# A change to a kernel

A Trainium2 kernel in raw Bass. Each change is traced through the code before it is run; then its result is given, and at the end why.

## The inputs

From the reference program:

~~~python
kernel_name = 'mk_adj_preln_d1_adj_r2_cc79fe'
_drawn_inputs = setup_inputs
def setup_inputs(seed: int=0):
    np.random.seed(seed)
    _w = jnp.asarray
    def _rec_inputs():
        import jax
        import jax.numpy as jnp
        _gk = jax.random.key(seed)
        x = -0.0002928 + 1 * jax.random.normal(jax.random.fold_in(_gk, 1), (64, 128, 128), jnp.float32)
        _a = jax.random.bernoulli(jax.random.fold_in(_gk, 2), 0.0625, (64, 128, 128))
        adj = _a.astype(jnp.int32)
        return (x, adj)
    x, adj = _rec_inputs()
    def _L0_gnn_setup():
        import jax, jax.numpy as jnp
        import numpy as np
        OUT = 128
        NUM_LAYERS = 3
        def _gru_cell(inp, h, w_ih, w_hh, b_ih, b_hh):
            gi = inp @ w_ih.T + b_ih
            gh = h @ w_hh.T + b_hh
            i_r, i_z, i_n = jnp.split(gi, 3, axis=-1)
            h_r, h_z, h_n = jnp.split(gh, 3, axis=-1)
            r = jax.nn.sigmoid(i_r + h_r)
            z = jax.nn.sigmoid(i_z + h_z)
            n = jnp.tanh(i_n + r * h_n)
            return (1.0 - z) * n + z * h
        key = jax.random.key(seed)
        ks = jax.random.split(key, 8)
        B, N, D = (32, 256, 128)
        x = jax.random.normal(ks[0], (B, N, D), dtype=jnp.float32)
        adj = jax.random.randint(ks[1], (B, N, N), 0, 2, dtype=jnp.int32)
        s = 1.0 / np.sqrt(OUT)
        weight = jax.random.uniform(ks[2], (NUM_LAYERS, OUT, OUT), jnp.float32, -s, s)
        w_ih = jax.random.uniform(ks[3], (3 * OUT, OUT), jnp.float32, -s, s)
        w_hh = jax.random.uniform(ks[4], (3 * OUT, OUT), jnp.float32, -s, s)
        b_ih = jax.random.uniform(ks[5], (3 * OUT,), jnp.float32, -s, s)
        b_hh = jax.random.uniform(ks[6], (3 * OUT,), jnp.float32, -s, s)
        return {'x': x, 'adj': adj, 'weight': weight, 'w_ih': w_ih, 'w_hh': w_hh, 'b_ih': b_ih, 'b_hh': b_hh}
    _L0_gnn_all = _L0_gnn_setup()
    _L0_gnn_in = {k: v for k, v in _L0_gnn_all.items() if k in ('weight', 'w_ih', 'w_hh', 'b_ih', 'b_hh')}
    del _L0_gnn_all
    return {'x': x, 'adj': adj, 'L0_gnn_weight': _L0_gnn_in['weight'], 'L0_gnn_w_ih': _L0_gnn_in['w_ih'], 'L0_gnn_w_hh': _L0_gnn_in['w_hh'], 'L0_gnn_b_ih': _L0_gnn_in['b_ih'], 'L0_gnn_b_hh': _L0_gnn_in['b_hh']}
def setup_inputs(seed=0):
    import zlib
    import numpy as np
    out = dict(_drawn_inputs(seed))
    spreads = {}
    factors = {}
    for name, (base, spread) in spreads.items():
        noise = np.random.default_rng([zlib.crc32(name.encode()), seed]).standard_normal(out[name].shape)
        drawn = base * np.exp(spread * noise) if base else spread * noise
        out[name] = jnp.asarray(drawn.astype(out[name].dtype))
    for name, factor in factors.items():
        out[name] = (out[name] * factor).astype(out[name].dtype)
    return out
~~~

## The kernel

This version passes the check below.

~~~python
from contextlib import ExitStack
import concourse.bass as bass
from concourse import mybir
def gnn_residual_kernel(nc, x, adj, weight, w_ih, w_hh, b_ih, b_hh, out):
    f32, f32r, i32 = mybir.dt.float32, mybir.dt.float32r, mybir.dt.int32
    ALU = mybir.AluOpType
    ACT = mybir.ActivationFunctionType
    B, N, D = x.shape
    L = weight.shape[0]
    P = 128
    assert N == P and D == P and L == 3
    PER = 4
    COLS = PER * N
    GROUPS = B // PER
    EPS = 1e-5
    order = []
    for i in range(GROUPS + L - 1):
        order += [(l, i - l) for l in range(L) if 0 <= i - l < GROUPS]
    STEPS = len(order)
    at = {s: n for n, s in enumerate(order)}
    def transpose_slot(n):
        l, g = order[n]
        return max(n - 2, 0) if l == 0 else at[(l - 1, g)] + 2
    def aggregate_slot(n):
        return max(transpose_slot(n), n - 1)
    FIRST = 3 * L + 2
    PERIOD = 2 * L
    ROUNDS = (STEPS - 7 - FIRST) // PERIOD
    AFTER = FIRST + ROUNDS * PERIOD
    LAST = STEPS + 2
    x_v = x.rearrange("b n d -> n b d")
    adj_v = adj.rearrange("b s t -> s b t")
    out_v = out.rearrange("b n d -> n b d")
    ctx = ExitStack()
    with ctx:
        def sb(name, shape, dt=f32):
            return ctx.enter_context(nc.sbuf_tensor(name, shape, dt))
        def sem(name):
            return ctx.enter_context(nc.semaphore(name))
        def layer_sems(name):
            return [sem(f"{name}_{l}") for l in range(L)]
        x_all = sb("x_all", [P, B * D])
        mask_all = sb("mask_all", [P, B * N], f32r)
        adj_raw = [sb(f"adj_raw{p}", [P, PER, N], i32) for p in range(2)]
        out_rows = [sb(f"out_rows{p}", [P, PER, D]) for p in range(2)]
        ident = sb("ident", [P, P])
        w_nat = sb("w_nat", [P, L, P])
        wih_nat = sb("wih_nat", [P, 3, P])
        whh_nat = sb("whh_nat", [P, 3, P])
        wT = sb("wT", [P, L, P])
        wihT = sb("wihT", [P, 3 * P])
        v_hi = [sb(f"v_hi{l}", [P, 3 * P], f32r) for l in range(L)]
        v_lo = [sb(f"v_lo{l}", [P, 3 * P], f32r) for l in range(L)]
        whh_hi = sb("whh_hi", [P, 3 * P], f32r)
        whh_lo = sb("whh_lo", [P, 3 * P], f32r)
        bi = sb("bi", [P, 3])
        bh = sb("bh", [P, 3])
        b_rz = sb("b_rz", [P, 2])
        half_power = sb("half_power", [P, PER])
        stats = [sb(f"stats{p}", [P, PER, 6]) for p in range(2)]
        mean_var = [sb(f"mean_var{p}", [P, PER, 2]) for p in range(2)]
        var_eps = [sb(f"var_eps{p}", [P, PER]) for p in range(2)]
        rstd = [sb(f"rstd{p}", [P, PER]) for p in range(2)]
        normed = sb("normed", [P, COLS])
        relu_nat = [sb(f"relu_nat{p}", [P, COLS]) for p in range(2)]
        nat_hi = [sb(f"nat_hi{l}", [P, COLS], f32r) for l in range(L)]
        nat_lo = [sb(f"nat_lo{l}", [P, COLS], f32r) for l in range(L)]
        g_hi = [sb(f"g_hi{l}", [P, COLS], f32r) for l in range(L)]
        g_lo = [sb(f"g_lo{l}", [P, COLS], f32r) for l in range(L)]
        h = [[sb(f"h{l}_{p}", [P, COLS]) for p in range(2)] for l in range(L + 1)]
        h_hi = [[sb(f"h_hi{l}_{p}", [P, COLS], f32r) for p in range(2)] for l in range(L)]
        h_lo = [[sb(f"h_lo{l}_{p}", [P, COLS], f32r) for p in range(2)] for l in range(L)]
        r_sb = [sb(f"r{l}", [P, COLS]) for l in range(L)]
        z_sb = [sb(f"z{l}", [P, COLS]) for l in range(L)]
        rh = [sb(f"rh{l}", [P, COLS]) for l in range(L)]
        n_sb = [sb(f"n{l}", [P, COLS]) for l in range(L)]
        zd = [sb(f"zd{l}", [P, COLS]) for l in range(L)]
        def bank(name):
            return ctx.enter_context(nc.psum_tensor(name, [P, COLS], f32))
        ps_t, ps_out, ps_g, ps_hn = bank("ps_t"), bank("ps_out"), bank("ps_g"), bank("ps_hn")
        ps_r, ps_in, ps_z, ps_w = bank("ps_r"), bank("ps_in"), bank("ps_z"), bank("ps_w")
        ps_whhT, ps_wihT, ps_wT, ps_v = ps_hn, ps_r, ps_in, [ps_z, ps_w, ps_out]
        x_loaded = [sem(f"x_loaded{p}") for p in range(2)]
        adj_loaded = [sem(f"adj_loaded{p}") for p in range(2)]
        stored = [sem(f"stored{p}") for p in range(2)]
        w_loaded, wih_loaded, whh_loaded, b_loaded = sem("w_loaded"), sem("wih_loaded"), sem("whh_loaded"), sem("b_loaded")
        ident_zero, ident_ready, power_ready = sem("ident_zero"), sem("ident_ready"), sem("power_ready")
        wT_made, wihT_made, whhT_made, v_made = sem("wT_made"), sem("wihT_made"), sem("whhT_made"), sem("v_made")
        wT_ready, wihT_ready, bias_ready = sem("wT_ready"), sem("wihT_ready"), sem("bias_ready")
        weights_hi, weights_lo = sem("weights_hi"), sem("weights_lo")
        bn_done, stats_done, var_done, rstd_done = sem("bn_done"), sem("stats_done"), sem("var_done"), sem("rstd_done")
        normed_done, relu_done, mask_done, h0_done = sem("normed_done"), sem("relu_done"), sem("mask_done"), sem("h0_done")
        transposed = layer_sems("transposed")
        nat_hi_done, nat_lo_done = layer_sems("nat_hi_done"), layer_sems("nat_lo_done")
        h_hi_done, h_lo_done = layer_sems("h_hi_done"), layer_sems("h_lo_done")
        aggregated = layer_sems("aggregated")
        g_hi_done, g_lo_done = layer_sems("g_hi_done"), layer_sems("g_lo_done")
        hn_made, r_made, in_made, z_made = (layer_sems(s) for s in ("hn_made", "r_made", "in_made", "z_made"))
        r_done, z_done, rh_done, pre_done = (layer_sems(s) for s in ("r_done", "z_done", "rh_done", "pre_done"))
        n_done, diff_done, zd_done, h_done = (layer_sems(s) for s in ("n_done", "diff_done", "zd_done", "h_done"))
        out_transposed, out_ready = sem("out_transposed"), sem("out_ready")
        class Step:
            def __init__(self, n, it):
                self.n, self.l, self.g0 = n, *order[n]
                self.it = it
                self.g = self.g0 + 2 * it
                self.parity = self.g0 % 2
                self.pair = self.g0 // 2 + it
                self.in_loop = not isinstance(it, int)
            def before(self):
                return Step(self.n - 1, self.it) if self.n else None
        def steps_in(slot_of, s, it):
            return [Step(n, it) for n in range(max(s - 3, 0), min(s + 6, STEPS)) if slot_of(n) == s]
        transpose_order = sorted(range(STEPS), key=lambda n: (transpose_slot(n), n))
        def transposed_before(st):
            i = transpose_order.index(st.n)
            return Step(transpose_order[i - 1], st.it) if i else None
        def first_steps(s, it, lead, done):
            n = s + lead
            return [Step(n, it)] if n < STEPS and order[n][0] == 0 and order[n][1] >= done else []
        def run_slots(eng, slot):
            for s in range(FIRST):
                slot(s, 0)
            with eng.Fori(0, ROUNDS) as it:
                for s in range(FIRST, FIRST + PERIOD):
                    slot(s, it)
            for s in range(AFTER, LAST):
                slot(s, 0)
        def gates(s, it):
            return [Step(s, it)] if 0 <= s < STEPS else []
        EARLY = [Step(at[(0, g)], 0) for g in range(3)]
        block = ctx.enter_context(nc.Block())
        @block.sync
        def _(sp):
            def load(g, p):
                sp.dma_start(x_all[:, bass.ts(g, COLS)].rearrange("n (b d) -> n b d", d=D),
                             x_v[:, bass.ts(g, PER), :]).then_inc(x_loaded[p], 16)
                sp.dma_start(adj_raw[p][:, :, :], adj_v[:, bass.ts(g, PER), :]).then_inc(adj_loaded[p], 16)
            def load_after(g, p):
                sp.wait_ge(stats_done, g + 1)
                sp.wait_ge(mask_done, g + 1)
                load(g + 2, p)
            def store(g, p):
                sp.wait_ge(out_ready, g + 1)
                sp.dma_start(out_v[:, bass.ts(g, PER), :], out_rows[p][:, :, :]).then_inc(stored[p], 16)
            STORES_BEHIND = 4
            for p in range(2):
                load(p, p)
            for g in range(STORES_BEHIND):
                load_after(g, g % 2)
            with sp.Fori(0, (GROUPS - 2 - STORES_BEHIND) // 2) as it:
                for p in range(2):
                    load_after(2 * it + (STORES_BEHIND + p), p)
                    store(2 * it + p, p)
            for g in range(GROUPS - 2 - STORES_BEHIND, GROUPS):
                store(g, g % 2)
            for p in range(2):
                sp.wait_ge(stored[p], 16 * (GROUPS // 2))
        @block.gpsimd
        def _(pool):
            pool.memset(ident[:, :], 0.0).then_inc(ident_zero, 1)
            pool.memset(half_power[:, :], -0.5).then_inc(power_ready, 1)
            pool.wait_ge(ident_zero, 1)
            pool.affine_select(out=ident[:, :], in_=ident[:, :], compare_op=ALU.not_equal, fill=1.0, base=0,
                               pattern=[[-1, P]], channel_multiplier=1).then_inc(ident_ready, 1)
            pool.wait_ge(power_ready, 1)
            def inverse_deviation(st):
                pool.wait_ge(var_done, st.g + 1)
                pool.tensor_tensor(rstd[st.parity][:, :], var_eps[st.parity][:, :], half_power[:, :], ALU.pow) \
                    .then_inc(rstd_done, 1)
            def first_nat_lo(st):
                pool.wait_ge(nat_hi_done[0], st.g + 1)
                if st.g0 or st.in_loop:
                    pool.wait_ge(aggregated[0], st.g)
                pool.tensor_tensor(nat_lo[0][:, :], relu_nat[st.parity][:, :], nat_hi[0][:, :].bitcast(f32),
                                   ALU.subtract).then_inc(nat_lo_done[0], 1)
            def difference(st):
                pool.wait_ge(n_done[st.l], st.g + 1)
                if st.l == 0:
                    pool.wait_ge(h0_done, st.g + 1)
                if st.g0 or st.in_loop:
                    pool.wait_ge(h_done[st.l], st.g)
                pool.tensor_tensor(zd[st.l][:, :], h[st.l][st.parity][:, :], n_sb[st.l][:, :], ALU.subtract) \
                    .then_inc(diff_done[st.l], 1)
            def update(st):
                pool.wait_ge(z_done[st.l], st.g + 1)
                pool.wait_ge(diff_done[st.l], st.g + 1)
                pool.tensor_tensor(zd[st.l][:, :], z_sb[st.l][:, :], zd[st.l][:, :], ALU.mult) \
                    .then_inc(zd_done[st.l], 1)
            def state_lo(st):
                pool.wait_ge(h_hi_done[st.l + 1], st.g + 1)
                pool.tensor_tensor(h_lo[st.l + 1][st.parity][:, :], h[st.l + 1][st.parity][:, :],
                                   h_hi[st.l + 1][st.parity][:, :].bitcast(f32), ALU.subtract) \
                    .then_inc(h_lo_done[st.l + 1], 1)
            def slot(s, it):
                if s == 0:
                    for st in EARLY[:2]:
                        inverse_deviation(st)
                        first_nat_lo(st)
                    inverse_deviation(EARLY[2])
                for st in gates(s - 1, it):
                    difference(st)
                    update(st)
                for st in gates(s - 2, it):
                    if st.l < L - 1:
                        state_lo(st)
                for st in first_steps(s, it, 4, 3):
                    inverse_deviation(st)
                for st in first_steps(s, it, 3, 2):
                    first_nat_lo(st)
            run_slots(pool, slot)
        @block.scalar
        def _(act):
            act.dma_start(w_nat[:, :, :], weight.rearrange("l d e -> d l e")).then_inc(w_loaded, 16)
            act.dma_start(wih_nat[:, :, :], w_ih.rearrange("(c p) e -> p c e", p=P)).then_inc(wih_loaded, 16)
            act.dma_start(whh_nat[:, :, :], w_hh.rearrange("(c p) e -> p c e", p=P)).then_inc(whh_loaded, 16)
            with nc.allow_non_contiguous_dma(reason="two columns of biases"):
                act.dma_start(bi[:, :], b_ih.rearrange("(c p) -> p c", p=P)).then_inc(b_loaded, 16)
                act.dma_start(bh[:, :], b_hh.rearrange("(c p) -> p c", p=P)).then_inc(b_loaded, 16)
            act.wait_ge(wT_made, 1)
            act.copy(wT[:, :, :].rearrange("p l d -> p (l d)"), ps_wT[:, 0:L * P]).then_inc(wT_ready, 1)
            act.wait_ge(whhT_made, 1)
            act.copy(whh_hi[:, :], ps_whhT[:, 0:3 * P]).then_inc(weights_hi, 1)
            for l in range(L):
                act.wait_ge(v_made, l + 1)
                act.copy(v_hi[l][:, :], ps_v[l][:, 0:3 * P]).then_inc(weights_hi, 1)
            def first_nat_hi(st):
                act.wait_ge(relu_done, st.g + 1)
                if st.g0 or st.in_loop:
                    act.wait_ge(aggregated[0], st.g)
                act.copy(nat_hi[0][:, :], relu_nat[st.parity][:, :]).then_inc(nat_hi_done[0], 1)
            def transposed_hi(st):
                act.wait_ge(transposed[st.l], st.g + 1)
                if st.l == 0:
                    if st.g0 >= 2 or st.in_loop:
                        act.wait_ge(z_made[0], st.g - 1)
                        act.wait_ge(diff_done[0], st.g - 1)
                    act.copy(h_hi[0][st.parity][:, :], ps_t[:, :]).then_inc(h_hi_done[0], 1)
                    act.copy(h[0][st.parity][:, :], ps_t[:, :]).then_inc(h0_done, 1)
                else:
                    if st.g0 or st.in_loop:
                        act.wait_ge(aggregated[st.l], st.g)
                    act.copy(nat_hi[st.l][:, :], ps_t[:, :]).then_inc(nat_hi_done[st.l], 1)
            def aggregate_hi(st):
                act.wait_ge(aggregated[st.l], st.g + 1)
                if st.g0 or st.in_loop:
                    act.wait_ge(z_made[st.l], st.g)
                act.copy(g_hi[st.l][:, :], ps_g[:, :]).then_inc(g_hi_done[st.l], 1)
            def reset_gate(st):
                act.wait_ge(r_made[st.l], st.g + 1)
                if st.g0 or st.in_loop:
                    act.wait_ge(rh_done[st.l], st.g)
                act.activation(r_sb[st.l][:, :], ps_r[:, :], ACT.Sigmoid, bias=b_rz[:, 0:1]).then_inc(r_done[st.l], 1)
            def update_gate(st):
                act.wait_ge(z_made[st.l], st.g + 1)
                if st.g0 or st.in_loop:
                    act.wait_ge(zd_done[st.l], st.g)
                act.activation(z_sb[st.l][:, :], ps_z[:, :], ACT.Sigmoid, bias=b_rz[:, 1:2]).then_inc(z_done[st.l], 1)
            def candidate(st):
                act.wait_ge(pre_done[st.l], st.g + 1)
                if st.g0 or st.in_loop:
                    act.wait_ge(h_done[st.l], st.g)
                act.activation(n_sb[st.l][:, :], rh[st.l][:, :], ACT.Tanh, bias=bi[:, 2:3]).then_inc(n_done[st.l], 1)
            def state_hi(st):
                act.wait_ge(h_done[st.l], st.g + 1)
                if st.g0 >= 2 or st.in_loop:
                    act.wait_ge(z_made[st.l + 1], st.g - 1)
                act.copy(h_hi[st.l + 1][st.parity][:, :], h[st.l + 1][st.parity][:, :]).then_inc(h_hi_done[st.l + 1], 1)
            def slot(s, it):
                if s == 0:
                    for st in EARLY[:2]:
                        first_nat_hi(st)
                    act.wait_ge(bias_ready, 1)
                for st in gates(s - 1, it):
                    update_gate(st)
                for st in steps_in(transpose_slot, s, it):
                    transposed_hi(st)
                own = [st for st in steps_in(aggregate_slot, s, it) if st.n == s]
                for st in own:
                    aggregate_hi(st)
                for st in gates(s, it):
                    reset_gate(st)
                for st in gates(s - 1, it):
                    if st.l < L - 1:
                        state_hi(st)
                for st in steps_in(aggregate_slot, s, it):
                    if st.n > s:
                        aggregate_hi(st)
                for st in gates(s, it):
                    candidate(st)
                for st in first_steps(s, it, 3, 2):
                    first_nat_hi(st)
            run_slots(act, slot)
        @block.vector
        def _(dve):
            def mask_and_statistics(st):
                dve.wait_ge(x_loaded[st.parity], 16 * (st.pair + 1))
                for b in range(PER):
                    ins = dve.bn_stats(stats[st.parity][:, b, :], x_all[:, bass.ds(st.g * COLS + b * D, D)])
                ins.then_inc(bn_done, 1)
                dve.wait_ge(adj_loaded[st.parity], 16 * (st.pair + 1))
                dve.wait_ge(bn_done, st.g + 1)
                dve.tensor_scalar(mask_all[:, bass.ts(st.g, COLS)],
                                  adj_raw[st.parity][:, :, :].rearrange("s b t -> s (b t)"),
                                  0, None, ALU.not_equal).then_inc(mask_done, 1)
                for b in range(PER):
                    ins = dve.bn_aggr(mean_var[st.parity][:, b, :], stats[st.parity][:, b, :])
                ins.then_inc(stats_done, 1)
                dve.wait_ge(stats_done, st.g + 1)
                dve.tensor_scalar(var_eps[st.parity][:, :], mean_var[st.parity][:, :, 1], EPS, None, ALU.add) \
                    .then_inc(var_done, 1)
            def normalise(st):
                dve.wait_ge(rstd_done, st.g + 1)
                for b in range(PER):
                    ins = dve.tensor_scalar(normed[:, b * D:(b + 1) * D], x_all[:, bass.ds(st.g * COLS + b * D, D)],
                                            mean_var[st.parity][:, b, 0:1], rstd[st.parity][:, b:b + 1],
                                            ALU.subtract, ALU.mult)
                ins.then_inc(normed_done, 1)
                dve.wait_ge(normed_done, st.g + 1)
                if st.g0 >= 2 or st.in_loop:
                    dve.wait_ge(nat_lo_done[0], st.g - 1)
                    dve.wait_ge(transposed[0], st.g - 1)
                dve.tensor_scalar(relu_nat[st.parity][:, :], normed[:, :], 0.0, None, ALU.max).then_inc(relu_done, 1)
            def transposed_lo(st):
                if st.l == 0:
                    dve.wait_ge(h0_done, st.g + 1)
                    dve.tensor_tensor(h_lo[0][st.parity][:, :], ps_t[:, :], h_hi[0][st.parity][:, :].bitcast(f32),
                                      ALU.subtract).then_inc(h_lo_done[0], 1)
                else:
                    dve.wait_ge(nat_hi_done[st.l], st.g + 1)
                    dve.tensor_tensor(nat_lo[st.l][:, :], ps_t[:, :], nat_hi[st.l][:, :].bitcast(f32),
                                      ALU.subtract).then_inc(nat_lo_done[st.l], 1)
            def aggregate_lo(st):
                dve.wait_ge(g_hi_done[st.l], st.g + 1)
                dve.tensor_tensor(g_lo[st.l][:, :], ps_g[:, :], g_hi[st.l][:, :].bitcast(f32), ALU.subtract) \
                    .then_inc(g_lo_done[st.l], 1)
            def reset_product(st):
                dve.wait_ge(hn_made[st.l], st.g + 1)
                dve.wait_ge(r_done[st.l], st.g + 1)
                if st.g0 or st.in_loop:
                    dve.wait_ge(n_done[st.l], st.g)
                dve.scalar_tensor_tensor(out=rh[st.l][:, :], in0=ps_hn[:, :], scalar=bh[:, 2:3], in1=r_sb[st.l][:, :],
                                         op0=ALU.add, op1=ALU.mult).then_inc(rh_done[st.l], 1)
            def candidate_input(st):
                dve.wait_ge(in_made[st.l], st.g + 1)
                dve.wait_ge(rh_done[st.l], st.g + 1)
                dve.tensor_tensor(rh[st.l][:, :], ps_in[:, :], rh[st.l][:, :], ALU.add).then_inc(pre_done[st.l], 1)
            def new_state(st):
                dve.wait_ge(zd_done[st.l], st.g + 1)
                dve.tensor_tensor(h[st.l + 1][st.parity][:, :], n_sb[st.l][:, :], zd[st.l][:, :], ALU.add) \
                    .then_inc(h_done[st.l], 1)
            def residual(st):
                dve.wait_ge(out_transposed, st.g + 1)
                if st.g0 >= 2 or st.in_loop:
                    dve.wait_ge(stored[st.parity], 16 * st.pair)
                dve.tensor_tensor(out_rows[st.parity][:, :, :].rearrange("n b d -> n (b d)"), ps_out[:, :],
                                  x_all[:, bass.ts(st.g, COLS)], ALU.add).then_inc(out_ready, 1)
            mask_and_statistics(EARLY[0])
            normalise(EARLY[0])
            dve.wait_ge(wihT_made, 1)
            dve.tensor_copy(wihT[:, :], ps_wihT[:, 0:3 * P]).then_inc(wihT_ready, 1)
            dve.wait_ge(weights_hi, 1)
            dve.tensor_tensor(whh_lo[:, :], ps_whhT[:, 0:3 * P], whh_hi[:, :].bitcast(f32), ALU.subtract) \
                .then_inc(weights_lo, 1)
            dve.wait_ge(b_loaded, 32)
            dve.tensor_tensor(b_rz[:, :], bi[:, 0:2], bh[:, 0:2], ALU.add).then_inc(bias_ready, 1)
            for l in range(L):
                dve.wait_ge(weights_hi, l + 2)
                dve.tensor_tensor(v_lo[l][:, :], ps_v[l][:, 0:3 * P], v_hi[l][:, :].bitcast(f32), ALU.subtract) \
                    .then_inc(weights_lo, 1)
            def slot(s, it):
                if s == 0:
                    for st in EARLY[1:]:
                        mask_and_statistics(st)
                        normalise(st)
                for st in steps_in(transpose_slot, s, it):
                    transposed_lo(st)
                for st in steps_in(aggregate_slot, s, it):
                    if st.n == s:
                        aggregate_lo(st)
                for st in first_steps(s, it, 4, 3):
                    mask_and_statistics(st)
                for st in first_steps(s, it, 3, 3):
                    normalise(st)
                for st in gates(s - 1, it):
                    new_state(st)
                for st in gates(s, it):
                    reset_product(st)
                    candidate_input(st)
                for st in steps_in(aggregate_slot, s, it):
                    if st.n > s:
                        aggregate_lo(st)
                for st in gates(s - 2, it):
                    if st.l == L - 1:
                        residual(st)
            run_slots(dve, slot)
        @block.tensor
        def _(pe):
            def transpose4(dst, src):
                for b in range(PER):
                    ins = pe.transpose(dst[:, b * P:(b + 1) * P], src[:, b * P:(b + 1) * P], ident[:, :])
                return ins
            def transpose_state(st):
                if st.l == 0:
                    src = relu_nat[st.parity]
                    pe.wait_ge(relu_done, st.g + 1)
                else:
                    src = h[st.l][st.parity]
                    pe.wait_ge(h_done[st.l - 1], st.g + 1)
                last = transposed_before(st)
                if last and last.l == 0:
                    pe.wait_ge(h_lo_done[0], last.g + 1)
                elif last:
                    pe.wait_ge(nat_lo_done[last.l], last.g + 1)
                transpose4(ps_t, src).then_inc(transposed[st.l], 1)
            def transpose_out(st):
                pe.wait_ge(h_done[L - 1], st.g + 1)
                if st.g0 or st.in_loop:
                    pe.wait_ge(out_ready, st.g)
                transpose4(ps_out, h[L][st.parity]).then_inc(out_transposed, 1)
            def aggregate(st):
                pe.wait_ge(nat_hi_done[st.l], st.g + 1)
                pe.wait_ge(nat_lo_done[st.l], st.g + 1)
                if st.l == 0:
                    pe.wait_ge(mask_done, st.g + 1)
                last = st.before()
                if last:
                    pe.wait_ge(g_lo_done[last.l], last.g + 1)
                for b in range(PER):
                    cols = slice(b * P, (b + 1) * P)
                    mask = mask_all[:, bass.ds(st.g * COLS + b * N, N)]
                    pe.matmul(ps_g[:, cols], nat_hi[st.l][:, cols], mask, start=True, stop=False)
                    ins = pe.matmul(ps_g[:, cols], nat_lo[st.l][:, cols], mask, start=False, stop=True)
                ins.then_inc(aggregated[st.l], 1)
            def product(ps, w_hi, w_lo, gate, a_hi, a_lo, start, stop):
                cols = slice(gate * P, (gate + 1) * P)
                pe.matmul(ps[:, :], w_hi[:, cols], a_hi[:, :], start=start, stop=False)
                pe.matmul(ps[:, :], w_hi[:, cols], a_lo[:, :], start=False, stop=False)
                return pe.matmul(ps[:, :], w_lo[:, cols], a_hi[:, :], start=False, stop=stop)
            def state_part(st, ps, gate, stop):
                return product(ps, whh_hi, whh_lo, gate, h_hi[st.l][st.parity], h_lo[st.l][st.parity], True, stop)
            def aggregate_part(st, ps, gate, start):
                return product(ps, v_hi[st.l], v_lo[st.l], gate, g_hi[st.l], g_lo[st.l], start, True)
            def hidden_candidate(st):
                pe.wait_ge(h_hi_done[st.l], st.g + 1)
                pe.wait_ge(h_lo_done[st.l], st.g + 1)
                last = st.before()
                if last:
                    pe.wait_ge(rh_done[last.l], last.g + 1)
                state_part(st, ps_hn, 2, True).then_inc(hn_made[st.l], 1)
            def reset(st):
                last = st.before()
                if last:
                    pe.wait_ge(r_done[last.l], last.g + 1)
                state_part(st, ps_r, 0, False)
                pe.wait_ge(g_hi_done[st.l], st.g + 1)
                pe.wait_ge(g_lo_done[st.l], st.g + 1)
                aggregate_part(st, ps_r, 0, False).then_inc(r_made[st.l], 1)
            def input_candidate(st):
                last = st.before()
                if last:
                    pe.wait_ge(pre_done[last.l], last.g + 1)
                aggregate_part(st, ps_in, 2, True).then_inc(in_made[st.l], 1)
            def update(st):
                last = st.before()
                if last:
                    pe.wait_ge(z_done[last.l], last.g + 1)
                state_part(st, ps_z, 1, False)
                aggregate_part(st, ps_z, 1, False).then_inc(z_made[st.l], 1)
            pe.wait_ge(ident_ready, 1)
            pe.wait_ge(w_loaded, 16)
            for l in range(L):
                ins = pe.transpose(ps_wT[:, l * P:(l + 1) * P], w_nat[:, l, :], ident[:, :])
            ins.then_inc(wT_made, 1)
            pe.wait_ge(wih_loaded, 16)
            for c in range(3):
                ins = pe.transpose(ps_wihT[:, c * P:(c + 1) * P], wih_nat[:, c, :], ident[:, :])
            ins.then_inc(wihT_made, 1)
            pe.wait_ge(whh_loaded, 16)
            for c in range(3):
                ins = pe.transpose(ps_whhT[:, c * P:(c + 1) * P], whh_nat[:, c, :], ident[:, :])
            ins.then_inc(whhT_made, 1)
            pe.wait_ge(wT_ready, 1)
            pe.wait_ge(wihT_ready, 1)
            for l in range(L):
                pe.matmul(ps_v[l][:, 0:3 * P], wT[:, l, :], wihT[:, :], start=True, stop=True).then_inc(v_made, 1)
            def slot(s, it):
                if s == 0:
                    transpose_state(EARLY[0])
                    aggregate(EARLY[0])
                    pe.wait_ge(weights_lo, L + 1)
                for st in steps_in(transpose_slot, s, it):
                    if st.n:
                        transpose_state(st)
                for st in gates(s - 2, it):
                    if st.l == L - 1:
                        transpose_out(st)
                for st in steps_in(aggregate_slot, s, it):
                    if st.n == s and st.n:
                        aggregate(st)
                for st in gates(s, it):
                    hidden_candidate(st)
                    reset(st)
                for st in steps_in(aggregate_slot, s, it):
                    if st.n > s:
                        aggregate(st)
                for st in gates(s, it):
                    input_candidate(st)
                    update(st)
            run_slots(pe, slot)
_INS = ["x", "adj", "L0_gnn_weight", "L0_gnn_w_ih", "L0_gnn_w_hh", "L0_gnn_b_ih", "L0_gnn_b_hh"]
_OUTS = [((64, 128, 128), "float32")]
def kernel(**inputs):
    import numpy as _np
    import concourse.bacc as _bacc
    from concourse import mybir as _mybir
    from concourse.bass_utils import run_bass_kernel_spmd as _run
    nc = _bacc.Bacc("TRN2", target_bir_lowering=False, num_devices=1)
    arrays, args = {}, []
    for name in _INS:
        a = _np.ascontiguousarray(inputs[name])
        arrays[f"in_{name}_dram"] = a
        args.append(nc.dram_tensor(f"in_{name}_dram", a.shape, _mybir.dt.from_np(a.dtype), kind="ExternalInput").ap())
    for i, (shape, dtype) in enumerate(_OUTS):
        dt = _mybir.dt.from_np(_np.dtype(dtype))
        args.append(nc.dram_tensor(f"out_{i}_dram", shape, dt, kind="ExternalOutput").ap())
    gnn_residual_kernel(nc, *args)
    r = _run(nc, [arrays], core_ids=[0])
    return r.results[0]["out_0_dram"]
~~~

## The check

Each version is built for the chip and then run in the instruction-level simulator with its race detector on. The run must end, and the outputs must be finite and agree with the reference within bounds. A version can fail by a data race, a semaphore race, a deadlock, NaN or inf, wrong values, a read of memory that it has not written, or a refusal by the build. The simulator fills memory that was never written with NaN and refuses most reads of bytes that still belong to an earlier tile.

## Change 1, to the kernel above

~~~diff
--- before.py
+++ after.py
@@ -22,7 +22,7 @@
         l, g = order[n]
         return max(n - 2, 0) if l == 0 else at[(l - 1, g)] + 2
     def aggregate_slot(n):
-        return max(transpose_slot(n), n - 1)
+        return max(transpose_slot(n) if order[n][0] else 0, n - 1)
     FIRST = 3 * L + 2
     PERIOD = 2 * L
     ROUNDS = (STEPS - 7 - FIRST) // PERIOD
@@ -40,7 +40,7 @@
         def layer_sems(name):
             return [sem(f"{name}_{l}") for l in range(L)]
         x_all = sb("x_all", [P, B * D])
-        mask_all = sb("mask_all", [P, B * N], f32r)
+        mask_all = sb("mask_all", [P, B * N])
         adj_raw = [sb(f"adj_raw{p}", [P, PER, N], i32) for p in range(2)]
         out_rows = [sb(f"out_rows{p}", [P, PER, D]) for p in range(2)]
         ident = sb("ident", [P, P])
@@ -57,14 +57,13 @@
         bh = sb("bh", [P, 3])
         b_rz = sb("b_rz", [P, 2])
         half_power = sb("half_power", [P, PER])
+        warm = sb("warm", [P, PER])
         stats = [sb(f"stats{p}", [P, PER, 6]) for p in range(2)]
         mean_var = [sb(f"mean_var{p}", [P, PER, 2]) for p in range(2)]
         var_eps = [sb(f"var_eps{p}", [P, PER]) for p in range(2)]
         rstd = [sb(f"rstd{p}", [P, PER]) for p in range(2)]
-        normed = sb("normed", [P, COLS])
         relu_nat = [sb(f"relu_nat{p}", [P, COLS]) for p in range(2)]
-        nat_hi = [sb(f"nat_hi{l}", [P, COLS], f32r) for l in range(L)]
-        nat_lo = [sb(f"nat_lo{l}", [P, COLS], f32r) for l in range(L)]
+        nat = [None] + [sb(f"nat{l}", [P, COLS]) for l in range(1, L)]
         g_hi = [sb(f"g_hi{l}", [P, COLS], f32r) for l in range(L)]
         g_lo = [sb(f"g_lo{l}", [P, COLS], f32r) for l in range(L)]
         h = [[sb(f"h{l}_{p}", [P, COLS]) for p in range(2)] for l in range(L + 1)]
@@ -79,7 +78,7 @@
             return ctx.enter_context(nc.psum_tensor(name, [P, COLS], f32))
         ps_t, ps_out, ps_g, ps_hn = bank("ps_t"), bank("ps_out"), bank("ps_g"), bank("ps_hn")
         ps_r, ps_in, ps_z, ps_w = bank("ps_r"), bank("ps_in"), bank("ps_z"), bank("ps_w")
-        ps_whhT, ps_wihT, ps_wT, ps_v = ps_hn, ps_r, ps_in, [ps_z, ps_w, ps_out]
+        ps_whhT, ps_wihT, ps_wT, ps_v = ps_hn, ps_r, ps_in, [ps_w, ps_out, ps_w]
         x_loaded = [sem(f"x_loaded{p}") for p in range(2)]
         adj_loaded = [sem(f"adj_loaded{p}") for p in range(2)]
         stored = [sem(f"stored{p}") for p in range(2)]
@@ -91,7 +90,7 @@
         bn_done, stats_done, var_done, rstd_done = sem("bn_done"), sem("stats_done"), sem("var_done"), sem("rstd_done")
         normed_done, relu_done, mask_done, h0_done = sem("normed_done"), sem("relu_done"), sem("mask_done"), sem("h0_done")
         transposed = layer_sems("transposed")
-        nat_hi_done, nat_lo_done = layer_sems("nat_hi_done"), layer_sems("nat_lo_done")
+        nat_done = layer_sems("nat_done")
         h_hi_done, h_lo_done = layer_sems("h_hi_done"), layer_sems("h_lo_done")
         aggregated = layer_sems("aggregated")
         g_hi_done, g_lo_done = layer_sems("g_hi_done"), layer_sems("g_lo_done")
@@ -109,8 +108,9 @@
                 self.in_loop = not isinstance(it, int)
             def before(self):
                 return Step(self.n - 1, self.it) if self.n else None
-        def steps_in(slot_of, s, it):
-            return [Step(n, it) for n in range(max(s - 3, 0), min(s + 6, STEPS)) if slot_of(n) == s]
+        def prepared(s, it):
+            return [(stage, Step(n, it)) for n in range(max(s - 3, 0), min(s + 6, STEPS))
+                    for stage, slot_of in (("transpose", transpose_slot), ("aggregate", aggregate_slot)) if slot_of(n) == s]
         transpose_order = sorted(range(STEPS), key=lambda n: (transpose_slot(n), n))
         def transposed_before(st):
             i = transpose_order.index(st.n)
@@ -168,12 +168,6 @@
                 pool.wait_ge(var_done, st.g + 1)
                 pool.tensor_tensor(rstd[st.parity][:, :], var_eps[st.parity][:, :], half_power[:, :], ALU.pow) \
                     .then_inc(rstd_done, 1)
-            def first_nat_lo(st):
-                pool.wait_ge(nat_hi_done[0], st.g + 1)
-                if st.g0 or st.in_loop:
-                    pool.wait_ge(aggregated[0], st.g)
-                pool.tensor_tensor(nat_lo[0][:, :], relu_nat[st.parity][:, :], nat_hi[0][:, :].bitcast(f32),
-                                   ALU.subtract).then_inc(nat_lo_done[0], 1)
             def difference(st):
                 pool.wait_ge(n_done[st.l], st.g + 1)
                 if st.l == 0:
@@ -194,10 +188,8 @@
                     .then_inc(h_lo_done[st.l + 1], 1)
             def slot(s, it):
                 if s == 0:
-                    for st in EARLY[:2]:
+                    for st in EARLY:
                         inverse_deviation(st)
-                        first_nat_lo(st)
-                    inverse_deviation(EARLY[2])
                 for st in gates(s - 1, it):
                     difference(st)
                     update(st)
@@ -206,8 +198,6 @@
                         state_lo(st)
                 for st in first_steps(s, it, 4, 3):
                     inverse_deviation(st)
-                for st in first_steps(s, it, 3, 2):
-                    first_nat_lo(st)
             run_slots(pool, slot)
         @block.scalar
         def _(act):
@@ -217,19 +207,18 @@
             with nc.allow_non_contiguous_dma(reason="two columns of biases"):
                 act.dma_start(bi[:, :], b_ih.rearrange("(c p) -> p c", p=P)).then_inc(b_loaded, 16)
                 act.dma_start(bh[:, :], b_hh.rearrange("(c p) -> p c", p=P)).then_inc(b_loaded, 16)
+            act.wait_ge(power_ready, 1)
+            act.activation(warm[:, :], half_power[:, :], ACT.Sigmoid)
             act.wait_ge(wT_made, 1)
             act.copy(wT[:, :, :].rearrange("p l d -> p (l d)"), ps_wT[:, 0:L * P]).then_inc(wT_ready, 1)
+            act.wait_ge(wihT_made, 1)
+            act.copy(wihT[:, :], ps_wihT[:, 0:3 * P]).then_inc(wihT_ready, 1)
             act.wait_ge(whhT_made, 1)
             act.copy(whh_hi[:, :], ps_whhT[:, 0:3 * P]).then_inc(weights_hi, 1)
-            for l in range(L):
+            def v_part_hi(l):
                 act.wait_ge(v_made, l + 1)
                 act.copy(v_hi[l][:, :], ps_v[l][:, 0:3 * P]).then_inc(weights_hi, 1)
-            def first_nat_hi(st):
-                act.wait_ge(relu_done, st.g + 1)
-                if st.g0 or st.in_loop:
-                    act.wait_ge(aggregated[0], st.g)
-                act.copy(nat_hi[0][:, :], relu_nat[st.parity][:, :]).then_inc(nat_hi_done[0], 1)
-            def transposed_hi(st):
+            def take_transposed(st):
                 act.wait_ge(transposed[st.l], st.g + 1)
                 if st.l == 0:
                     if st.g0 >= 2 or st.in_loop:
@@ -240,7 +229,7 @@
                 else:
                     if st.g0 or st.in_loop:
                         act.wait_ge(aggregated[st.l], st.g)
-                    act.copy(nat_hi[st.l][:, :], ps_t[:, :]).then_inc(nat_hi_done[st.l], 1)
+                    act.copy(nat[st.l][:, :], ps_t[:, :]).then_inc(nat_done[st.l], 1)
             def aggregate_hi(st):
                 act.wait_ge(aggregated[st.l], st.g + 1)
                 if st.g0 or st.in_loop:
@@ -267,29 +256,26 @@
                     act.wait_ge(z_made[st.l + 1], st.g - 1)
                 act.copy(h_hi[st.l + 1][st.parity][:, :], h[st.l + 1][st.parity][:, :]).then_inc(h_hi_done[st.l + 1], 1)
             def slot(s, it):
-                if s == 0:
-                    for st in EARLY[:2]:
-                        first_nat_hi(st)
-                    act.wait_ge(bias_ready, 1)
+                def take(own):
+                    for stage, st in prepared(s, it):
+                        if (st.n == s) == own:
+                            take_transposed(st) if stage == "transpose" else aggregate_hi(st)
                 for st in gates(s - 1, it):
                     update_gate(st)
-                for st in steps_in(transpose_slot, s, it):
-                    transposed_hi(st)
-                own = [st for st in steps_in(aggregate_slot, s, it) if st.n == s]
-                for st in own:
-                    aggregate_hi(st)
+                take(own=True)
+                if s == 0:
+                    v_part_hi(0)
+                    act.wait_ge(bias_ready, 1)
                 for st in gates(s, it):
                     reset_gate(st)
+                take(own=False)
+                for st in gates(s, it):
+                    candidate(st)
                 for st in gates(s - 1, it):
                     if st.l < L - 1:
                         state_hi(st)
-                for st in steps_in(aggregate_slot, s, it):
-                    if st.n > s:
-                        aggregate_hi(st)
-                for st in gates(s, it):
-                    candidate(st)
-                for st in first_steps(s, it, 3, 2):
-                    first_nat_hi(st)
+                if s + 1 in (1, 2):
+                    v_part_hi(s + 1)
             run_slots(act, slot)
         @block.vector
         def _(dve):
@@ -310,26 +296,22 @@
                 dve.tensor_scalar(var_eps[st.parity][:, :], mean_var[st.parity][:, :, 1], EPS, None, ALU.add) \
                     .then_inc(var_done, 1)
             def normalise(st):
+                rows = relu_nat[st.parity]
                 dve.wait_ge(rstd_done, st.g + 1)
+                if st.g0 >= 2 or st.in_loop:
+                    dve.wait_ge(aggregated[0], st.g - 1)
+                    dve.wait_ge(transposed[0], st.g - 1)
                 for b in range(PER):
-                    ins = dve.tensor_scalar(normed[:, b * D:(b + 1) * D], x_all[:, bass.ds(st.g * COLS + b * D, D)],
+                    ins = dve.tensor_scalar(rows[:, b * D:(b + 1) * D], x_all[:, bass.ds(st.g * COLS + b * D, D)],
                                             mean_var[st.parity][:, b, 0:1], rstd[st.parity][:, b:b + 1],
                                             ALU.subtract, ALU.mult)
                 ins.then_inc(normed_done, 1)
                 dve.wait_ge(normed_done, st.g + 1)
-                if st.g0 >= 2 or st.in_loop:
-                    dve.wait_ge(nat_lo_done[0], st.g - 1)
-                    dve.wait_ge(transposed[0], st.g - 1)
-                dve.tensor_scalar(relu_nat[st.parity][:, :], normed[:, :], 0.0, None, ALU.max).then_inc(relu_done, 1)
-            def transposed_lo(st):
-                if st.l == 0:
-                    dve.wait_ge(h0_done, st.g + 1)
-                    dve.tensor_tensor(h_lo[0][st.parity][:, :], ps_t[:, :], h_hi[0][st.parity][:, :].bitcast(f32),
-                                      ALU.subtract).then_inc(h_lo_done[0], 1)
-                else:
-                    dve.wait_ge(nat_hi_done[st.l], st.g + 1)
-                    dve.tensor_tensor(nat_lo[st.l][:, :], ps_t[:, :], nat_hi[st.l][:, :].bitcast(f32),
-                                      ALU.subtract).then_inc(nat_lo_done[st.l], 1)
+                dve.tensor_scalar(rows[:, :], rows[:, :], 0.0, None, ALU.max).then_inc(relu_done, 1)
+            def first_state_lo(st):
+                dve.wait_ge(h0_done, st.g + 1)
+                dve.tensor_tensor(h_lo[0][st.parity][:, :], ps_t[:, :], h_hi[0][st.parity][:, :].bitcast(f32),
+                                  ALU.subtract).then_inc(h_lo_done[0], 1)
             def aggregate_lo(st):
                 dve.wait_ge(g_hi_done[st.l], st.g + 1)
                 dve.tensor_tensor(g_lo[st.l][:, :], ps_g[:, :], g_hi[st.l][:, :].bitcast(f32), ALU.subtract) \
@@ -356,43 +338,49 @@
                 dve.tensor_tensor(out_rows[st.parity][:, :, :].rearrange("n b d -> n (b d)"), ps_out[:, :],
                                   x_all[:, bass.ts(st.g, COLS)], ALU.add).then_inc(out_ready, 1)
             mask_and_statistics(EARLY[0])
+            mask_and_statistics(EARLY[1])
             normalise(EARLY[0])
-            dve.wait_ge(wihT_made, 1)
-            dve.tensor_copy(wihT[:, :], ps_wihT[:, 0:3 * P]).then_inc(wihT_ready, 1)
             dve.wait_ge(weights_hi, 1)
             dve.tensor_tensor(whh_lo[:, :], ps_whhT[:, 0:3 * P], whh_hi[:, :].bitcast(f32), ALU.subtract) \
                 .then_inc(weights_lo, 1)
+            normalise(EARLY[1])
             dve.wait_ge(b_loaded, 32)
             dve.tensor_tensor(b_rz[:, :], bi[:, 0:2], bh[:, 0:2], ALU.add).then_inc(bias_ready, 1)
-            for l in range(L):
+            def v_part_lo(l):
                 dve.wait_ge(weights_hi, l + 2)
                 dve.tensor_tensor(v_lo[l][:, :], ps_v[l][:, 0:3 * P], v_hi[l][:, :].bitcast(f32), ALU.subtract) \
                     .then_inc(weights_lo, 1)
             def slot(s, it):
+                for stage, st in prepared(s, it):
+                    if st.n == s and stage == "aggregate":
+                        aggregate_lo(st)
+                    elif st.n == s and st.l == 0:
+                        first_state_lo(st)
                 if s == 0:
-                    for st in EARLY[1:]:
-                        mask_and_statistics(st)
-                        normalise(st)
-                for st in steps_in(transpose_slot, s, it):
-                    transposed_lo(st)
-                for st in steps_in(aggregate_slot, s, it):
-                    if st.n == s:
-                        aggregate_lo(st)
+                    v_part_lo(0)
+                    mask_and_statistics(EARLY[2])
+                    normalise(EARLY[2])
                 for st in first_steps(s, it, 4, 3):
                     mask_and_statistics(st)
                 for st in first_steps(s, it, 3, 3):
                     normalise(st)
+                for st in gates(s, it):
+                    reset_product(st)
+                for stage, st in prepared(s, it):
+                    if st.n > s and stage == "aggregate":
+                        aggregate_lo(st)
+                for st in gates(s, it):
+                    candidate_input(st)
                 for st in gates(s - 1, it):
                     new_state(st)
-                for st in gates(s, it):
-                    reset_product(st)
-                    candidate_input(st)
-                for st in steps_in(aggregate_slot, s, it):
-                    if st.n > s:
-                        aggregate_lo(st)
+                for stage, st in prepared(s, it):
+                    if st.n > s and stage == "transpose" and st.l == 0:
+                        first_state_lo(st)
                 for st in gates(s - 2, it):
                     if st.l == L - 1:
                         residual(st)
+                if s + 1 in (1, 2):
+                    v_part_lo(s + 1)
             run_slots(dve, slot)
         @block.tensor
         def _(pe):
@@ -411,7 +399,7 @@
                 if last and last.l == 0:
                     pe.wait_ge(h_lo_done[0], last.g + 1)
                 elif last:
-                    pe.wait_ge(nat_lo_done[last.l], last.g + 1)
+                    pe.wait_ge(nat_done[last.l], last.g + 1)
                 transpose4(ps_t, src).then_inc(transposed[st.l], 1)
             def transpose_out(st):
                 pe.wait_ge(h_done[L - 1], st.g + 1)
@@ -419,18 +407,20 @@
                     pe.wait_ge(out_ready, st.g)
                 transpose4(ps_out, h[L][st.parity]).then_inc(out_transposed, 1)
             def aggregate(st):
-                pe.wait_ge(nat_hi_done[st.l], st.g + 1)
-                pe.wait_ge(nat_lo_done[st.l], st.g + 1)
                 if st.l == 0:
+                    rows = relu_nat[st.parity]
+                    pe.wait_ge(relu_done, st.g + 1)
                     pe.wait_ge(mask_done, st.g + 1)
+                else:
+                    rows = nat[st.l]
+                    pe.wait_ge(nat_done[st.l], st.g + 1)
                 last = st.before()
                 if last:
                     pe.wait_ge(g_lo_done[last.l], last.g + 1)
                 for b in range(PER):
                     cols = slice(b * P, (b + 1) * P)
-                    mask = mask_all[:, bass.ds(st.g * COLS + b * N, N)]
-                    pe.matmul(ps_g[:, cols], nat_hi[st.l][:, cols], mask, start=True, stop=False)
-                    ins = pe.matmul(ps_g[:, cols], nat_lo[st.l][:, cols], mask, start=False, stop=True)
+                    ins = pe.matmul(ps_g[:, cols], rows[:, cols], mask_all[:, bass.ds(st.g * COLS + b * N, N)],
+                                    start=True, stop=True)
                 ins.then_inc(aggregated[st.l], 1)
             def product(ps, w_hi, w_lo, gate, a_hi, a_lo, start, stop):
                 cols = slice(gate * P, (gate + 1) * P)
@@ -482,31 +472,31 @@
             ins.then_inc(whhT_made, 1)
             pe.wait_ge(wT_ready, 1)
             pe.wait_ge(wihT_ready, 1)
-            for l in range(L):
+            def make_v(l):
+                if l == 2:
+                    pe.wait_ge(weights_lo, 2)
                 pe.matmul(ps_v[l][:, 0:3 * P], wT[:, l, :], wihT[:, :], start=True, stop=True).then_inc(v_made, 1)
+            make_v(0)
             def slot(s, it):
-                if s == 0:
-                    transpose_state(EARLY[0])
-                    aggregate(EARLY[0])
-                    pe.wait_ge(weights_lo, L + 1)
-                for st in steps_in(transpose_slot, s, it):
-                    if st.n:
-                        transpose_state(st)
+                def prepare(own):
+                    for stage, st in prepared(s, it):
+                        if (st.n == s) == own:
+                            transpose_state(st) if stage == "transpose" else aggregate(st)
+                prepare(own=True)
+                for st in gates(s, it):
+                    if s < FIRST and st.g0 == 0:
+                        pe.wait_ge(weights_lo, st.l + 2)
+                    hidden_candidate(st)
+                    reset(st)
+                prepare(own=False)
                 for st in gates(s - 2, it):
                     if st.l == L - 1:
                         transpose_out(st)
-                for st in steps_in(aggregate_slot, s, it):
-                    if st.n == s and st.n:
-                        aggregate(st)
-                for st in gates(s, it):
-                    hidden_candidate(st)
-                    reset(st)
-                for st in steps_in(aggregate_slot, s, it):
-                    if st.n > s:
-                        aggregate(st)
                 for st in gates(s, it):
                     input_candidate(st)
                     update(st)
+                if s + 1 in (1, 2):
+                    make_v(s + 1)
             run_slots(pe, slot)
 _INS = ["x", "adj", "L0_gnn_weight", "L0_gnn_w_ih", "L0_gnn_w_hh", "L0_gnn_b_ih", "L0_gnn_b_hh"]
 _OUTS = [((64, 128, 128), "float32")]
~~~

### Trace

1. Hunks in diff order.
   - `aggregate_slot` drops `transpose_slot` for layer 0.
   - `mask_all` becomes f32. `warm` is added; `normed`, `nat_hi` and `nat_lo` go; `nat[1..2]` arrives (SBUF use shrinks).
   - `ps_v` becomes `[ps_w, ps_out, ps_w]`. `nat_done` replaces two semaphore lists, and `prepared` replaces `steps_in`.
   - Pool loses `first_nat_lo`.
   - ACT gains the `warm` activation and the `wihT` copy, spreads `v_part_hi` over slots, and moves `state_hi` after `candidate`.
   - DVE normalises straight into `relu_nat`, spreads `v_part_lo`, and reorders its slot.
   - PE aggregates with one matmul per block, spreads `make_v`, moves `transpose_out` later, and gates on `weights_lo` per layer.

2. Slots. The order is 0:(0,0), 1:(0,1), 2:(1,0), 3:(0,2), 4:(1,1), 5:(2,0), 6:(0,3), 7:(1,2), ... For layer 0, `max(0, n-1)` equals the old value, since `transpose_slot` is `max(n-2, 0)`. The first hunk therefore changes no number. Slot 0 holds own n=0, then n=1. Slot 1 transposes 3. Slot 2 holds own 2, then aggregates 3. Slot 3 does 4. Slot 4 does 5, then transposes 6. From slot 5 on, slot s aggregates s+1 and transposes s+2. With 48 steps, the tail does 45 in slot 44, 46 in slot 45, and 47 as own in slot 47. All four users of `prepared` take the same ascending order.

3. Preamble. PE waits `wT_ready` and `wihT_ready`, both now from ACT, whose waits are `power_ready`, `wT_made`, `wihT_made` and `whhT_made`. None needs DVE. DVE waits `weights_hi` 1, which ACT gives before slot 0. `normalise(EARLY[1])` needs `rstd_done` 2, and Pool issues all three `inverse_deviation` calls in order. The third needs `var_done` 3, made later in DVE slot 0 without anything more from Pool. ACT's `bias_ready` comes from DVE's preamble. No cycle.

4. Does `ps_w` get overwritten while v0 is still read? `make_v(2)` runs at the end of slot 1 after `pe.wait_ge(weights_lo, 2)`. Increment 1 is `whh_lo`; increment 2 is `v_lo[0]`, itself after `weights_hi` 2, the ACT copy of v0. Both readers are done. `ps_out` holds v1 from slot 0; `transpose_out` first writes it in slot 7, after PE waited `weights_lo` 3 at n=2. `ps_hn` is freed by `weights_lo` 2 before step 0, `ps_r` by `wihT_ready`, and `ps_in` by `wT_ready`.

5. Are the v weights ready per layer? The waits are n=0: 2, n=2: 3, n=5: 4. DVE gives 2 in slot 0, 3 at the end of slot 0 and 4 at the end of slot 1. `v_part_hi(1)` waits `v_made` 2, issued at the end of PE slot 0 after `update(0)`, which waits on nothing ACT does later. Each of these semaphores has one incrementing engine, and the increments come in program order.

6. Slot 0 by hand.
   - PE: transpose 0, aggregate 0, wait `weights_lo` 2, hidden, reset, transpose 1, aggregate 1, input, update, `make_v(1)`.
   - ACT: takes 0, `aggregate_hi` 0, `v_part_hi(0)`, reset gate, takes 1, `aggregate_hi` 1, candidate.
   - DVE: `first_state_lo` 0, `aggregate_lo` 0, `v_part_lo(0)`, group 2 statistics and normalise, `reset_product`, `aggregate_lo` 1, `candidate_input`, `first_state_lo` 1.
   
   PE's transpose 3 in slot 1 needs `h_lo_done[0]` 2, the last of those, which needs only `in_made` and `h0_done` already on the way.

7. Is `relu_nat` overwritten while PE reads it? `normalise` now writes it in the first instructions, but the waits moved above them: `aggregated[0]` and `transposed[0]` at g-1, the counts that finish group g-2. Group 2 waits for 1 and 1, from PE's own n=0. The in-place maximum follows `normed_done`; the Vector page of the Trainium skill warns that same-engine read-after-write needs a semaphore, and this wait supplies it. PE reads only after `relu_done`.

8. `ps_t` and `nat`. For layers above 0 ACT alone reads `ps_t`, and the next transpose waits `nat_done`. For layer 0 it waits `h_lo_done[0]`, which follows `h0_done`, which follows both ACT reads. ACT and DVE never overlap on that bank. `nat[l]` is rewritten only after `aggregated[l]` reaches g. `nat[0]` is None and only layers 1 and 2 index it.

9. Does the moved `state_hi` stall a middle trip? In slot s, ACT runs candidate(s) and then state_hi(s-1). DVE runs reset_product(s), aggregate_lo(s+1), candidate_input(s), new_state(s-1). new_state(s-1) needs Pool's update(s-1), fed by ACT's update gate at the start of slot s. Pool's state_lo(s-2) needs state_hi from slot s-1. PE's transpose of s+2 above layer 0 needs new_state(s-2), slot s-1. Every edge points backward or down the slot.

10. Tight spots. Steps 0 and 1 share layer 0: candidate(1) waits `h_done[0]` 1; new_state(0) follows candidate_input(1), which does not need candidate(1). Step 2's `h_lo[1]` comes from Pool slot 2 after update(1), fed by PE slot 1. Step 47: transpose needs new_state(45) in slot 46, and candidate(47) needs new_state(46), after candidate_input(47). All close.

11. Reuse of `h[l+1]` by new_state for group g. Readers of g-2 are the transpose, state_hi, state_lo and Pool's difference. Difference(2) precedes update(3) on Pool, with diff_done waited, and DVE waits `zd_done` for step 3. At the end, h[3] for step 47 follows residual(44), slot 46. Ordered.

12. Operands. `rows` and `mask_all` are both f32, so the operand types match, and each block is one start/stop matmul; full precision replaces the split. `first_state_lo` reads one PSUM input. `warm` reads `half_power` after `power_ready`, writes a buffer nobody reads, and leaves bias at its default, a line not printed. The `wihT` copy is PSUM to SBUF on ACT, legal. `s + 1 in (1, 2)` uses Python integers, and the loop body starts at 11, so nothing leaks into it.

13. Tail of the loop. ROUNDS is (48-7-11)//6 = 5 and AFTER is 41; slot 40 aggregates 41 and transposes 42, slot 41 continues with 42 and 43. No trip is dropped.

14. The riskiest new access is `ps_w` reused for v2, closed by `pe.wait_ge(weights_lo, 2)`; next comes `relu_nat` written early, closed by the moved `aggregated[0]` wait. No fault was found; the residue is the default bias of `warm`. The forecast is a pass.

Verdict before the run: it passes the check (chance of passing: 90 in 100).

### Result

The version passed the check.

## Why change 1 passed

A near version failed with a data race:

~~~text
RaceCondition: Single-core race (core 0)
WRITE(normed) without proper synchronization with prior op READ(normed) which is DVE instruction #25, but this WRITE is only synchronized with DVE instructions through #24.
Prior Instruction I-865 : DVE TensorScalarPtr wait:S[normed_done]>=1 out=[dt.float32@relu_nat0_set:[[512, 128], [1, 512]]] in=[dt.float32@normed_set:[[512, 128], [1, 512]], 0] op0=AluOpType.max reverse0=False op1=AluOpType.bypass reverse1=False apply_transpose=False is_tensor_scalar_addr=False is_scalar_tensor_tensor=False is_tensor_tensor_scan=False negate_second_output=False  update:S[relu_done]++1
[cut]
~~~

From that version to this one:

~~~diff
--- before.py
+++ after.py
@@ -63,5 +63,4 @@
         var_eps = [sb(f"var_eps{p}", [P, PER]) for p in range(2)]
         rstd = [sb(f"rstd{p}", [P, PER]) for p in range(2)]
-        normed = sb("normed", [P, COLS])
         relu_nat = [sb(f"relu_nat{p}", [P, COLS]) for p in range(2)]
         nat = [None] + [sb(f"nat{l}", [P, COLS]) for l in range(1, L)]
@@ -298,15 +297,16 @@
                     .then_inc(var_done, 1)
             def normalise(st):
+                rows = relu_nat[st.parity]
                 dve.wait_ge(rstd_done, st.g + 1)
+                if st.g0 >= 2 or st.in_loop:
+                    dve.wait_ge(aggregated[0], st.g - 1)
+                    dve.wait_ge(transposed[0], st.g - 1)
                 for b in range(PER):
-                    ins = dve.tensor_scalar(normed[:, b * D:(b + 1) * D], x_all[:, bass.ds(st.g * COLS + b * D, D)],
+                    ins = dve.tensor_scalar(rows[:, b * D:(b + 1) * D], x_all[:, bass.ds(st.g * COLS + b * D, D)],
                                             mean_var[st.parity][:, b, 0:1], rstd[st.parity][:, b:b + 1],
                                             ALU.subtract, ALU.mult)
                 ins.then_inc(normed_done, 1)
                 dve.wait_ge(normed_done, st.g + 1)
-                if st.g0 >= 2 or st.in_loop:
-                    dve.wait_ge(aggregated[0], st.g - 1)
-                    dve.wait_ge(transposed[0], st.g - 1)
-                dve.tensor_scalar(relu_nat[st.parity][:, :], normed[:, :], 0.0, None, ALU.max).then_inc(relu_done, 1)
+                dve.tensor_scalar(rows[:, :], rows[:, :], 0.0, None, ALU.max).then_inc(relu_done, 1)
             def first_state_lo(st):
                 dve.wait_ge(h0_done, st.g + 1)
~~~

The place most likely to break was `normalise`. In the near version all groups shared one `normed` buffer. Group 0's maximum read it, and group 1's first `tensor_scalar` wrote it again with no wait that covers that read: `rstd_done` 2 rests on `var_done` 2, which DVE incremented before that maximum, and `weights_hi` 1 needs nothing from DVE. The message names the pair: I-865, the maximum waiting `normed_done` >= 1 and incrementing `relu_done`, read `normed`; the next WRITE was "only synchronized with DVE instructions through #24", and the read is #25. In the near version as in this one, nothing printed on DVE waits `relu_done`.

This version drops `normed` and works in `rows = relu_nat[st.parity]`. Groups 0 and 1 use different buffers. Group g meets the buffer of g-2, and the waits on `aggregated[0]` and `transposed[0]` at g-1 now stand before the first write. PE reached those counts only after `relu_done` of g-2, so they order the DVE maximum as well as PE's reads. `normed_done` separates the in-place maximum from its four producers.

The original kernel also had `normed`. There `dve.wait_ge(weights_lo...)` did not exist either; between EARLY[0] and EARLY[1] stood `wihT_made`, reached by PE without DVE, but later `weights_hi` waits for v copies that needed DVE's `wihT_ready`, issued after the maximum. `mask_and_statistics(EARLY[1])` also stood between the two there, and its `bn_done` wait covers the maximum; the near version, like this one, runs it before `normalise(EARLY[0])`. The rule is the message's; the Vector page of the Trainium skill says the related thing of a read after a write, that on one engine it needs a semaphore; the pair here is a write after a read.

On a chip. No chip run of this version is shown, and a pass in the simulator leaves that open.

The trace in hindsight. Step 7 decided it: the moved waits and `normed_done` cover the new writes to `relu_nat`. It did not say that those waits also order DVE's own earlier maximum, through `relu_done` and PE.

Step 2 is false in "All four users of `prepared` take the same ascending order": five loops on three engines read it (one on ACT, three on DVE, one on PE), and in slot 0 DVE runs `aggregate_lo` 1 before `first_state_lo` 1, while PE transposes 1 before it aggregates 1. Step 6 is false in its "only": `aggregate_lo` 1 stands ahead of `first_state_lo` 1 and waits `g_hi_done[0]` 2, which ACT gives after `z_made[0]` 1. PE issues that `update(0)` without waiting for `first_state_lo` 1, so both conclusions hold. Step 11 is loose but its edges hold. Step 9 stands: `new_state(s-2)` runs in slot s-1.

Step 12 rested on the unprinted default bias of `warm`; the pass settles that for the check. The trace ranked the `ps_w` reuse first and `relu_nat` second; the near run raced in `normalise`, on `normed`, which this version no longer has, so it does not settle that ranking.

To carry over. To carry over: when a scratch buffer on VectorE is removed or shared between successive groups, check that a semaphore wait or an explicit drain orders the previous group's last read or write before the next group's first write, even on the same engine.
